# A change to a kernel

A Trainium2 kernel in raw Bass for eight cores. Each change is traced through the code before it is run; then its result is given, and at the end why.

## The inputs

From the reference program:

~~~python
kernel_name = 'mk_seq_postln_d1_jaxref_2048_f8dc83'
def setup_inputs(seed: int = 0):
    np.random.seed(seed)
    _w = jnp.asarray
    def _L0_attn_setup():
        import jax, jax.numpy as jnp
        import numpy as np
        H = 16
        QK_NOPE = 128
        QK_ROPE = 64
        QK_HEAD = 192
        V_HEAD = 128
        KV_LORA = 512
        Q_LORA = 1536
        HIDDEN = 2048
        ROPE_THETA = 500000.0
        EPS = 1e-06
        def _rms_norm(x, w, eps=EPS):
            var = jnp.mean(x * x, axis=-1, keepdims=True)
            return w * (x * jax.lax.rsqrt(var + eps))
        def _rotate_half(x):
            d = x.shape[-1] // 2
            return jnp.concatenate([-x[..., d:], x[..., :d]], axis=-1)
        def _rope_cos_sin(T, dim, theta, dtype):
            inv_freq = 1.0 / theta ** (jnp.arange(0, dim, 2, dtype=jnp.float32) / dim)
            t = jnp.arange(T, dtype=jnp.float32)
            freqs = jnp.outer(t, inv_freq)
            emb = jnp.concatenate([freqs, freqs], axis=-1)
            return (jnp.cos(emb).astype(dtype), jnp.sin(emb).astype(dtype))
        def _apply_rope_interleave(q, k, cos, sin):
            def deint(x):
                return jnp.concatenate([x[..., 0::2], x[..., 1::2]], axis=-1)
            q, k = (deint(q), deint(k))
            cos = cos[None, None]
            sin = sin[None, None]
            q_e = q * cos + _rotate_half(q) * sin
            k_e = k * cos + _rotate_half(k) * sin
            return (q_e, k_e)
        key = jax.random.key(seed)
        ks = jax.random.split(key, 8)
        s = 0.02
        B, T = (2, 2048)
        return {'x': jax.random.normal(ks[0], (B, T, HIDDEN), jnp.float32), 'q_a_w': jax.random.normal(ks[1], (HIDDEN, Q_LORA), jnp.float32) * s, 'q_a_ln_w': jnp.ones((Q_LORA,), jnp.float32), 'q_b_w': jax.random.normal(ks[2], (Q_LORA, H * QK_HEAD), jnp.float32) * s, 'kv_a_w': jax.random.normal(ks[3], (HIDDEN, KV_LORA + QK_ROPE), jnp.float32) * s, 'kv_a_ln_w': jnp.ones((KV_LORA,), jnp.float32), 'kv_b_w': jax.random.normal(ks[4], (KV_LORA, H * (QK_NOPE + V_HEAD)), jnp.float32) * s, 'o_w': jax.random.normal(ks[5], (H * V_HEAD, HIDDEN), jnp.float32) * s}
    _L0_attn_in = _L0_attn_setup()
    def _L0_ffn_setup():
        import jax, jax.numpy as jnp
        import numpy as np
        B, T, D, F, E, K = (2, 1024, 2048, 768, 16, 2)
        key = jax.random.key(seed)
        k0, k1, k2, k3, k4 = jax.random.split(key, 5)
        scale = 0.02
        return {'x': jax.random.normal(k0, (B, T, D), dtype=jnp.float32), 'router_w': jax.random.normal(k1, (D, E), dtype=jnp.float32) * scale, 'gate_w': jax.random.normal(k2, (E, D, F), dtype=jnp.float32) * scale, 'up_w': jax.random.normal(k3, (E, D, F), dtype=jnp.float32) * scale, 'down_w': jax.random.normal(k4, (E, F, D), dtype=jnp.float32) * scale}
    _L0_ffn_in = _L0_ffn_setup()
    _d = {
        "L0_attn_x": _L0_attn_in["x"],
        "L0_attn_q_a_w": _L0_attn_in["q_a_w"],
        "L0_attn_q_a_ln_w": _L0_attn_in["q_a_ln_w"],
        "L0_attn_q_b_w": _L0_attn_in["q_b_w"],
        "L0_attn_kv_a_w": _L0_attn_in["kv_a_w"],
        "L0_attn_kv_a_ln_w": _L0_attn_in["kv_a_ln_w"],
        "L0_attn_kv_b_w": _L0_attn_in["kv_b_w"],
        "L0_attn_o_w": _L0_attn_in["o_w"],
        "L0_ffn_router_w": _L0_ffn_in["router_w"],
        "L0_ffn_gate_w": _L0_ffn_in["gate_w"],
        "L0_ffn_up_w": _L0_ffn_in["up_w"],
        "L0_ffn_down_w": _L0_ffn_in["down_w"],
    }
    _x0 = _d["L0_attn_x"]
    _d["L0_attn_x"] = jax.random.normal(jax.random.fold_in(jax.random.key(seed), 1), (8, 2048, 2048), dtype=_x0.dtype)
    del _x0
    return _d
~~~

## The kernel

This version passes the check below. Parts that the changes do not touch are left out, as marked.

~~~python
import contextlib
import numpy as np
import ml_dtypes
import concourse.bass as bass
import concourse.mybir as mybir
from concourse.alu_op_type import AluOpType as ALU
from concourse.bass_utils import run_bass_kernel_spmd
F32 = mybir.dt.float32
BF16 = mybir.dt.bfloat16
U32 = mybir.dt.uint32
AF = mybir.ActivationFunctionType
AX = mybir.AxisListType
H = 16
KV_LORA = 512
Q_LORA = 1536
D = 2048
E = 16
FF = 768
T = 2048
# ... lines 20 to 31 left out
NPR = H // 2
NTT = T // 512
NRT = T // 128
def _deint():
    return np.concatenate([np.arange(0, 64, 2), np.arange(1, 64, 2)])
def host_prep(inputs):
    d = {}
    cols = np.arange(H * 192).reshape(H, 192)
    qbp = np.concatenate([cols[:, :128].reshape(-1),
                          cols[:, 128:][:, _deint()].reshape(-1)])
    cols = np.arange(H * 256).reshape(H, 256)
# ... lines 43 to 108 left out
def fence(eng, inst, sem, n):
    inst.then_inc(sem, 1)
    eng.wait_ge(sem, n)
# ... lines 112 to 116 left out
        return nc.dram_tensor(name, shape, dt, kind="ExternalInput").ap()
    def dscr(name, shape, dt):
        return nc.dram_tensor(name, shape, dt, kind="Internal").ap()
    C.x = din("x", [T, D], F32)
    C.qa_w = din("qa_w", [NQAC, 128, NDC * 128], F32)
    C.pair_w = din("pair_w", [NPR, 128, NQAC * 384 + NKVC * 512], F32)
    C.kva_w = din("kva_w", [128, 5 * 2048], F32)
    C.o_w = din("o_w", [4, 128, NDC * 512], F32)
    C.r_w = din("r_w", [128, NDC * E], F32)
    C.gate_w = din("gate_w", [E, NFF, 128, NDC * 128], F32)
    C.up_w = din("up_w", [E, NFF, 128, NDC * 128], F32)
    C.down_w = din("down_w", [E, 4, 128, NFF * 512], F32)
    C.qa_ln = din("qa_ln", [128, NQAC], F32)
    C.kva_ln = din("kva_ln", [128, NKVC], F32)
    C.c_cos = din("c_cos", [128, T], F32)
    C.c_sin = din("c_sin", [128, T], F32)
    C.c_mask = din("c_mask", [128, 128], BF16)
    C.c_half = din("c_half", [128, 256], BF16)
    C.c_ident_bf = din("c_ident_bf", [128, 128], BF16)
    C.c_ones_bf = din("c_ones_bf", [128, 128], BF16)
    C.c_ltri = din("c_ltri", [128, 128], BF16)
    C.c_erow = din("c_erow", [128, E], F32)
    C.d_ow = dscr("d_ow", [4, 128, NDC * 512], BF16)
    C.d_ot = dscr("d_ot", [NTT, 128, H * 512], BF16)
    C.d_y1bf = dscr("d_y1bf", [T, D], BF16)
    C.d_expout = dscr("d_expout", [E * CAP + 128, D], BF16)
    C.out = nc.dram_tensor("out", [T, D], F32, kind="ExternalOutput").ap()
def stage_front(nc, C, st):
    sb = lambda n, s, dt: st.enter_context(nc.sbuf_tensor(n, s, dt))
    ps = lambda n, s, dt: st.enter_context(nc.psum_tensor(n, s, dt))
# ... lines 147 to 150 left out
    sqb = sb("f_sqb", [128, 2, 512], BF16)
    rstd = sb("f_rstd", [128, 2, 512], F32)
# ... lines 153 to 162 left out
    sem = lambda n: C.semaphore(nc, "f_" + n)
# ... lines 164 to 167 left out
    s_tr, s_te, s_mm, s_ev, s_sq, s_st = (sem("transposed"), sem("transposed_ev"), sem("group"), sem("group_ev"),
# ... lines 169 to 175 left out
    with nc.Block() as blk:
        @blk.sync
        def _(sy):
            for dst, src in [(C.ident_bf, C.c_ident_bf), (C.ones_bf, C.c_ones_bf), (C.half_t, C.c_half), (C.mask_t, C.c_mask),
                             (C.qa_ln_t, C.qa_ln), (C.kva_ln_t, C.kva_ln)]:
                sy.dma_start(dst[:], src[:]).then_inc(s_id if dst is C.ident_bf else s_cst, 16)
            for tt in range(NTT):
                if tt:
                    sy.wait_ge(s_rb, tt)
                sy.dma_start(cs[:, 0, :], C.c_cos[:, tt * 512:(tt + 1) * 512]).then_inc(s_cs, 16)
                sy.dma_start(cs[:, 1, :], C.c_sin[:, tt * 512:(tt + 1) * 512]).then_inc(s_cs, 16)
                sy.wait_ge(s_ev, tt * NG + ROPE + 1)
                rotate_half(sy, rtm, rp32, s_ro)
        @blk.gpsimd
        def _(gp):
# ... lines 191 to 215 left out
        def _(te):
# ... lines 217 to 227 left out
            def stat(tt, i):
# ... lines 229 to 236 left out
                te.wait_ge(s_sq, n + 1)
# ... lines 238 to 254 left out
            for tt in range(NTT):
                te.wait_ge(s_te, 8 * (tt + 1))
                for i in range(NG):
# ... lines 258 to 262 left out
                    if i == 8:
# ... lines 264 to 266 left out
                        te.matmul(p_r[:], C.half_t[:, 0:128], sqr[:], start=True, stop=True).then_inc(s_pk, 1)
# ... lines 268 to 272 left out
        def _(se):
            def root(p, n, k, width, s_done, c):
                se.wait_ge(s_st, n)
                fence(se, se.activation(rstd[:, k, :], p[:], AF.Ln, scale=1.0 / width, bias=C.eps_rms[:]), s_ln, c)
                se.activation(rstd[:, k, :], rstd[:, k, :], AF.Exp, scale=-0.5).then_inc(s_done, 1)
# ... lines 278 to 302 left out
            se.wait_ge(s_nq, NTT - 1)
            root(p_q, 16 * NTT, 1, Q_LORA, s_rq, 2 * NTT)
        @blk.vector
        def _(ve):
# ... lines 307 to 328 left out
            for tt in range(NTT):
                t0 = tt * 512
                for i in range(NG):
                    if i != ROPE:
# ... lines 333 to 337 left out
                        ve.tensor_tensor(sqb[:, n % 2, :], C.B[:, c:c + 512], C.B[:, c:c + 512],
                                         ALU.mult).then_inc(s_sq, 1)
# ... lines 340 to 344 left out
                    if i == 6:
# ... lines 346 to 353 left out
                        ve.tensor_tensor(sqr[:], rpb[:], rpb[:], ALU.mult).then_inc(s_s6, 1)
                    if i == 9:
                        ve.wait_ge(s_pk, tt + 1)
                        ve.tensor_reduce(krm[:, tt:tt + 1], p_r[:], AX.X, ALU.max).then_inc(s_k2, 1)
# ... lines 358 to 363 left out
            for f in range(NQAC):
                norm_q(NTT - 1, f)
            ve.wait_ge(s_k2, NTT)
            ve.tensor_reduce(C.krmax[:], krm[:], AX.X, ALU.max)
class Fence:
    def __init__(self, eng, sem):
        self.eng, self.sem, self.n = eng, sem, 0
    def __call__(self, inst):
# ... lines 372 to 379 stand in the diff
NU = 4 * len(UNITS)
STEPS = [(q, hh, kt) for q in range(NTT) for hh in range(2) for kt in range(4 * q + 4)]
NS = len(STEPS)
LAST = [i for i, (q, hh, kt) in enumerate(STEPS) if kt == 4 * q + 3]
TOTAL = sum(LENGTH[UNITS[u % 12][0]] for u in range(NU))
FILL = [sum(LENGTH[UNITS[w % 12][0]] for w in range(u)) * (NS - 6) // TOTAL for u in range(NU)]
def units_at(p, s):
    if p + 1 >= NPR:
        return []
    return [u for u in range(NU) if FILL[u] == s]
def ots_at(p, s):
    r = [(p, i) for i in range(8) if LAST[i] + 3 == s]
# ... lines 392 to 414 stand in the diff
    WQR, WKN, WKV, WP = NQAC * 256, NQAC * 384, NQAC * 384 + NKVC * 256, NQAC * 384 + NKVC * 512
    VW = 132
# ... lines 417 to 421 left out
    qr = [sb("qr0", [128, T], BF16), sb("qr1", [128, T], BF16)]
    v = [sb("v0", [128, 2, NRT, VW], BF16), sb("v1", [128, 2, NRT, VW], BF16)]
# ... lines 424 to 432 stand in the diff
    rz = sb("rz", [128, 4], F32)
    ob = sb("ob", [128, 2 * 512], BF16)
    ot = sb("ot", [128, 4 * 512], BF16)
    p_s = [ps("p_s%d" % i, [128, 512], F32) for i in range(2)]
# ... lines 437 to 453 stand in the diff
            def load(n):
                if n >= 2:
                    gp.wait_ge(s_gm, 28 * (n - 1))
                gp.dma_start(pw[n % 2][:, 0:WP], C.pair_w[n]).then_inc(s_w[n % 2], 16)
            load(1)
            gp.dma_start(C.rwt[:], C.r_w[:]).then_inc(C.s_rw, 16)
            for n in range(NPR):
                for tt in range(4):
                    tb = slice(tt * 512, tt * 512 + 512)
                    for u in UNITS:
                        if u not in SQUARE:
                            continue
                        k = SQUARE[u]
# ... lines 467 to 474 stand in the diff
                        else:
                            gp.wait_ge(s_gf, n * 28 + tt * 7 + GROUP[u] + 1)
                            src = kT[n % 2][:, hb] if u[0] == "K" else qT[n % 2][:, hb]
                        gp.tensor_tensor(d, src, src, ALU.mult).then_inc(s_sq, 1)
                if n + 2 < NPR:
                    load(n + 2)
                if n < 4:
                    gp.dma_start(C.d_ow[n], C.o_w[n]).then_inc(s_oc[n], 16)
            for dc in range(4):
                gp.wait_ge(s_oc[dc], 16)
            gp.wait_ge(s_gm, 28 * NPR)
            for dc in range(4):
# ... lines 487 to 492 stand in the diff
                w, t0 = pw[n % 2], tt * 512
                if (kind, hh) in GROUP:
                    g = n * 28 + tt * 7 + GROUP[kind, hh]
# ... lines 496 to 515 left out
                    else:
                        for r in range(2):
                            t1 = KVN + t0 + hh * 256 + r * 128
# ... lines 519 to 521 left out
                                              start=(c == 0), stop=(c == NKVC - 1))
                    m.then_inc(s_gm, 1)
# ... lines 524 to 545 stand in the diff
                    te.wait_ge(s_gf, 28 * (p + 1))
                    te.wait_ge(s_rr, 4 * (p + 1))
# ... lines 548 to 552 left out
                te.matmul(out, kT[p % 2][:, hh * T + kt * 128: hh * T + (kt + 1) * 128],
# ... lines 554 to 560 left out
            def av(g):
                p, (q, hh, kt) = g // NS, STEPS[g % NS]
                te.wait_ge(s_ex, g + 1)
                k = p * 8 + 2 * q + hh
                if kt == 0 and k:
                    te.wait_ge(s_n, 2 * k - 1)
                for b in range(max(kt - 4 * q, 0), 4):
                    m = te.matmul(p_a[(2 * k + b // 2) % 3][:, b % 2, :], eT[:, (g % 4) * 512 + b * 128:(g % 4) * 512 + (b + 1) * 128],
                                  v[p % 2][:, hh, kt, 0:129], start=(kt == 0 and b % 2 == 0),
# ... lines 570 to 585 stand in the diff
                for s in range(NS):
                    g = p * NS + s
                    for o in ots_at(p, s):
# ... lines 589 to 594 stand in the diff
            out_transposed(NPR - 1, 7)
        @blk.scalar
# ... lines 597 to 603 stand in the diff
            bound(0)
            for g in range(NPR * NS):
                p, (q, hh, kt) = g // NS, STEPS[g % NS]
                if g % NS == NS - 1 and p + 1 < NPR:
                    bound(p + 1)
                se.wait_ge(s_s, g + 1)
                if g >= 4:
                    se.wait_ge(s_av, g - 3)
                j = max(kt - 4 * q, 0) * 128
                se.activation(eT[:, (g % 4) * 512 + j:(g % 4 + 1) * 512], p_s[g % 2][:, j:512], AF.Exp,
                              bias=mneg[:, (p % 2) * 2 + hh:(p % 2) * 2 + hh + 1]).then_inc(s_ex, 1)
        @blk.vector
        def _(ve):
            step = Fence(ve, s_b)
            def unit(n, u):
                kind, hh = UNITS[u % 12]
                tt = u // 12
                t0 = tt * 512
                if u == 0 and n >= 2:
                    ve.wait_ge(s_av, NS * (n - 1))
                if (kind, hh) in GROUP:
# ... lines 625 to 628 left out
                    if kind == "R":
                        i = ve.tensor_scalar(r32[:], pg[:], SCALE, None, ALU.mult)
                    elif kind == "Q":
                        i = ve.tensor_scalar(qT[n % 2][:, hb], pg[:], SCALE, None, ALU.mult)
                    elif kind == "K":
                        i = ve.tensor_copy(kT[n % 2][:, hb], pg[:])
                    else:
                        k0 = tt * 4 + hh * 2
# ... lines 637 to 644 stand in the diff
                    ve.tensor_tensor(rtmp[:], rtmp[:], sinT[:, t0:t0 + 512], ALU.mult)
# ... lines 646 to 668 stand in the diff
                ve.wait_ge(s_z, 2 * k + b + 1)
                o = (i % 2) * 512 + b * 256
                ve.tensor_tensor(ob[:, o:o + 256].rearrange("p (a d) -> p a d", a=2), pa[:, :, 0:128],
# ... lines 672 to 685 stand in the diff
                    q, hh, kt = STEPS[s]
                    for o in ots_at(p, s):
# ... lines 688 to 693 stand in the diff
            out_transposed(NPR - 1, 7)
        @blk.sync
        def _(sy):
            for tt in range(NTT):
                tb = slice(tt * 512, (tt + 1) * 512)
# ... lines 699 to 702 left out
            def rows_moved(n, u):
                tt = u // 12
                if UNITS[u % 12][0] == "R":
                    if n * 4 + tt:
                        sy.wait_ge(s_rr, n * 4 + tt)
# ... lines 708 to 714 stand in the diff
                if (p, i) == (NPR - 1, 1):
                    sy.wait_ge(s_oo[0], 16 * (2 * p + 1))
                    sy.wait_ge(s_oo[1], 16 * (2 * p + 1))
                    sy.wait_ge(s_av, p * NS)
                    sy.dma_start(C.KQ0[:], C.d_ot[0]).then_inc(C.s_ot[0], 16)
            for u in range(NU):
                rows_moved(0, u)
            for p in range(NPR):
# ... lines 723 to 728 left out
            for i in range(4):
                sy.wait_ge(s_oo[i], 16 * NPR * 2)
NG = 4
def load_gu(C, gp, i):
    e, f = i // NFF, i % NFF
    gp.dma_start(C.gu[:, i % NG, 0:D], C.gate_w[e, f]).then_inc(C.s_gu[i % NG], 16)
    gp.dma_start(C.gu[:, i % NG, D:2 * D], C.up_w[e, f]).then_inc(C.s_gu[i % NG], 16)
def stage_oproj(nc, C, st):
    sb = lambda n, s, dt: st.enter_context(nc.sbuf_tensor(n, s, dt))
    ps = lambda n, s, dt: st.enter_context(nc.psum_tensor(n, s, dt))
# ... lines 739 to 743 left out
    bst = sb("bst", [128, 4, 6], F32)
    mv = sb("mv", [128, 2], F32)
    rstd = sb("rstd", [128, 1], F32)
    sd = sb("sd", [128, 1], F32)
# ... lines 748 to 766 left out
    p_o = [ps("p_o%d" % i, [128, 512], F32) for i in range(4)]
# ... lines 768 to 771 left out
    sem = lambda n: C.semaphore(nc, "op_" + n)
    s_iota, s_ls = sem("iota"), sem("listed")
    s_ot, s_xr = C.s_ot, [sem("x%d" % i) for i in range(3)]
    s_op, s_or, s_ag, s_rs, s_y1 = sem("oproj"), sem("resid"), sem("stats"), sem("rstd"), sem("y1")
# ... lines 776 to 778 left out
    s_sg, s_v, s_sd = sem("sigmoid"), sem("ve_step"), sem("std")
    with nc.Block() as blk:
        @blk.sync
        def _(sy):
            for rt in range(2):
                sy.dma_start(xr[:, rt, :], C.x[rt * 128:(rt + 1) * 128, :]).then_inc(s_xr[rt], 16)
            sy.dma_start(otq[1][:], C.d_ot[1]).then_inc(s_ot[1], 16)
            for rt in range(NRT):
                if rt + 2 < NRT:
                    if rt >= 1:
                        sy.wait_ge(s_y1, rt)
                    r = rt + 2
                    sy.dma_start(xr[:, r % 3, :], C.x[r * 128:(r + 1) * 128, :]).then_inc(s_xr[r % 3], 16)
                sy.wait_ge(s_y1, rt + 1)
                sy.dma_start(C.d_y1bf[rt * 128:(rt + 1) * 128, :], y1[:, rt % 3, :]).then_inc(s_ys[rt % 3], 16)
                if rt in (3, 7):
                    q = rt // 4 + 2
                    sy.wait_ge(s_op, 4 * (rt + 1))
                    sy.dma_start(otq[q % 2][:], C.d_ot[q]).then_inc(s_ot[q % 2], 16)
            for i in range(3):
                sy.wait_ge(s_ys[i], 16 * ((NRT - i + 2) // 3))
        @blk.gpsimd
        def _(gp):
            gp.iota(pcol[:], [[0, 1]], base=0, channel_multiplier=1,
                    allow_small_or_imprecise_dtypes=True).then_inc(s_iota, 1)
            gp.iota(row_n[:], [[1, 128]], base=1, channel_multiplier=0,
                    allow_small_or_imprecise_dtypes=True).then_inc(s_iota, 1)
            gp.iota(col_n[:], [[1, E * 4]], base=0, channel_multiplier=0,
                    allow_small_or_imprecise_dtypes=True).then_inc(s_iota, 1)
            for i in range(NG):
                load_gu(C, gp, i)
            gp.dma_start(C.dw0[:].rearrange("p (s w) -> p s w", s=4),
                         C.down_w[0].rearrange("s p w -> p s w")).then_inc(C.s_dw[0], 16)
        @blk.tensor
        def _(te):
# ... lines 814 to 839 left out
            def slots(rt):
# ... lines 841 to 844 left out
                te.matmul(p_c, C.ones_bf[:], isum[:, rt % 3, :], start=False, stop=True).then_inc(s_sl, 1)
            def lists(rt):
                te.wait_ge(s_au, rt + 1)
                for k in range(2):
                    m = te.matmul(p_g[:], ohl[:, rt % 2, k, :], ohh[:, rt % 2, k, :], start=(rt == 0 and k == 0),
                                  stop=(rt == NRT - 1 and k == 1))
                m.then_inc(s_ls, 1)
            te.wait_ge(C.s_rc, 32)
            te.wait_ge(C.s_rw, 16)
            for rt in range(NRT):
                if rt % 4 == 0:
                    te.wait_ge(s_ot[rt // 4 % 2], 16 * (rt // 8 + 1))
                for dc in range(4):
                    if rt == 0:
                        te.wait_ge(C.s_ow[dc], 16)
                    oproj(rt, dc)
                    if dc == 1 and rt >= 1:
                        transposed(rt - 1, 0)
                    if dc == 2 and rt >= 1:
                        transposed(rt - 1, 1)
                    if dc == 2 and rt >= 2:
# ... lines 866 to 877 stand in the diff
            lists(NRT - 1)
        @blk.scalar
        def _(se):
            for rt in range(NRT + 1):
                for g in range(2 if rt else 0):
                    i = rt * 2 - 2 + g
                    se.wait_ge(s_yt, i + 1)
                    if rt >= 3 and g == 0:
                        se.wait_ge(s_lg, rt - 2)
                    se.activation(y1T[:, (rt - 1) % 2, g * 1024:(g + 1) * 1024], p_t[i % 2][:].rearrange("p c t -> p (c t)"),
                                  AF.Copy).then_inc(s_ye, 1)
                if rt < NRT:
                    se.wait_ge(s_ag, rt + 1)
                    se.activation(sd[:], mv[:, 1:2], AF.Sqrt, bias=C.eps_ln[:]).then_inc(s_sd, 1)
            se.wait_ge(s_in, NRT)
            se.activation(wsig[:], dm[:], AF.Sigmoid).then_inc(s_sg, 1)
        @blk.vector
        def _(ve):
            step = Fence(ve, s_v)
            def norm(rt):
                x3 = xr[:, rt % 3, :]
                ve.wait_ge(s_xr[rt % 3], 16 * (rt // 3 + 1))
                for dc in range(4):
                    b = x3[:, dc * 512:(dc + 1) * 512]
                    ve.wait_ge(s_op, rt * 4 + dc + 1)
# ... lines 903 to 905 left out
                ve.bn_aggr(mv[:], bst[:]).then_inc(s_ag, 1)
                ve.wait_ge(s_sd, rt + 1)
# ... lines 908 to 911 left out
                ve.tensor_scalar(y1[:, rt % 3, :], x3, mv[:, 0:1], rstd[:], ALU.subtract,
                                 op1=ALU.mult).then_inc(s_y1, 1)
            def choose(rt):
# ... lines 915 to 925 left out
                ve.tensor_tensor(isum[:, (rt + 1) % 3, :], isum[:, rt % 3, :], ind[:, rt % 3, :],
                                 ALU.add).then_inc(s_in, 1)
# ... lines 928 to 963 left out
            ve.wait_ge(s_ls, NRT)
# ... lines 965 to 968 left out
            tw = C.tw[:].rearrange("p (r k) -> p r k", k=2)
            ve.tensor_copy(tw[:, :, 0], wsig[:])
            ve.tensor_scalar(tw[:, :, 1], wsig[:], -1.0, 1.0, ALU.mult, op1=ALU.add)
def stage_moe(nc, C, st):
    sb = lambda n, s, dt: st.enter_context(nc.sbuf_tensor(n, s, dt))
    ps = lambda n, s, dt: st.enter_context(nc.psum_tensor(n, s, dt))
# ... lines 975 to 985 left out
    sem = lambda n: C.semaphore(nc, "mo_" + n)
# ... lines 987 to 994 left out
    with nc.Block() as blk:
        @blk.sync
        def _(sy):
            for n in range(E * 4):
                sy.wait_ge(s_de, 4 * n + 4)
                sy.dma_start(C.d_expout[n * 128:(n + 1) * 128, :], stg[:, n % 3, :]).then_inc(s_st[n % 3], 16)
            for k in range(3):
                sy.wait_ge(s_st[k], 16 * ((E * 4 - k + 2) // 3))
        @blk.gpsimd
        def _(gp):
# ... lines 1005 to 1032 left out
        def _(te):
# ... lines 1034 to 1082 left out
        def _(se):
            def evacuated(e, k):
                if e >= E:
                    return
                b, half = k // 2, k % 2
                n = e * 8 + k
                se.wait_ge(s_xt, n + 1)
                if k == 0 and e >= 2:
                    se.wait_ge(s_u, (e - 1) * NFF)
                se.activation(xT[:, e % 2, half * 8:half * 8 + 8, b * 128:(b + 1) * 128], pt[n % 2][:],
                              AF.Copy).then_inc(s_xe[n % 2], 1)
            se.activation(sgb[:, 0, 0:1], C.eps_ln[:], AF.Silu)
            for k in range(0, 8, 2):
                evacuated(0, k)
            for e in range(E):
                for f in range(NFF):
                    i = e * NFF + f
                    se.wait_ge(s_g, i + 1)
                    if i >= 2:
                        se.wait_ge(s_h, i - 1)
                    se.activation(sgb[:, f % 2, :], pg[f % 2][:], AF.Silu).then_inc(s_si, 1)
                    for k in AFTER[f]:
                        evacuated(e + 1, k)
        @blk.vector
        def _(ve):
            ve.memset(zrow[:], 0.0).then_inc(s_zr, 1)
            for k in range(1, 8, 2):
                ve.wait_ge(s_xt, k + 1)
                ve.tensor_copy(xT[:, 0, 8:16, k // 2 * 128:(k // 2 + 1) * 128], pt[1][:]).then_inc(s_xe[1], 1)
            for e in range(E):
                for f in range(NFF):
                    i = e * NFF + f
                    ve.wait_ge(s_si, i + 1)
                    ve.wait_ge(s_u, i + 1)
                    if e >= 2 and f == 0:
                        ve.wait_ge(s_d, (e - 1) * 16)
                    ve.tensor_tensor(hT[:, e % 2, f, :], sgb[:, f % 2, :], pu[f % 2][:], ALU.mult).then_inc(s_h, 1)
                for m4 in range(4):
                    n = e * 4 + m4
                    if n >= 3:
                        ve.wait_ge(s_st[n % 3], 16 * (n // 3))
                    for ds in range(4):
                        ve.wait_ge(s_d, 4 * n + ds + 1)
# ... lines 1126 to 1149 stand in the diff
        def _(gp):
            gp.reg_mov(breg_e, E * CAP + 127)
# ... lines 1152 to 1158 stand in the diff
                                          bounds_check=breg_e, oob_is_err=False).then_inc(s_r[p], 16)
        @blk.sync
# ... lines 1161 to 1213 stand in the diff
    declare(nc, C)
    with contextlib.ExitStack() as st:
        sb = lambda n, s, dt: st.enter_context(nc.sbuf_tensor(n, s, dt))
        C.ident_bf = sb("ident_bf", [128, 128], BF16)
        C.ones_bf = sb("ones_bf", [128, 128], BF16)
        C.mask_t = sb("mask_t", [128, 128], BF16)
        C.half_t = sb("half_t", [128, 256], BF16)
        C.qa_ln_t = sb("qa_ln_t", [128, NQAC], F32)
        C.kva_ln_t = sb("kva_ln_t", [128, NKVC], F32)
        C.st_sum, C.st_sumsq = sb("st_sum", [128, 1], F32), sb("st_sumsq", [128, 1], F32)
        C.st_mu, C.st_var = sb("st_mu", [128, 1], F32), sb("st_var", [128, 1], F32)
        C.st_tmp, C.st_rstd = sb("st_tmp", [128, 1], F32), sb("st_rstd", [128, 1], F32)
        C.eps_rms, C.eps_ln = sb("eps_rms", [128, 1], F32), sb("eps_ln", [128, 1], F32)
        C.rwt = sb("rwt", [128, NDC * E], BF16)
        C.ltri_t = sb("ltri_t", [128, 128], BF16)
        C.erow_t = sb("erow_t", [128, E], F32)
        C.gidx = sb("gidx", [128, E * 4], U32)
        C.krmax = sb("krmax", [128, 1], F32)
        C.tsrc = sb("tsrc", [128, 2 * NRT], U32)
        C.tw = sb("tw", [128, 2 * NRT], F32)
        late = contextlib.ExitStack()
        with contextlib.ExitStack() as mid:
            C.B = mid.enter_context(nc.sbuf_tensor("B", [128, 16 * T], BF16))
            with contextlib.ExitStack() as inner:
# ... lines 1238 to 1246 left out
                C.s_ot = [C.semaphore(nc, "ot%d" % i) for i in range(2)]
# ... lines 1248 to 1273 left out
~~~

## The check

Each version is built for the chip and then run in the instruction-level simulator with its race detector on. The run must end, and the outputs must be finite and agree with the reference within bounds. A version can fail by a data race, a semaphore race, a deadlock, NaN or inf, wrong values, a read of memory that it has not written, or a refusal by the build. The simulator fills memory that was never written with NaN and refuses most reads of bytes that still belong to an earlier tile. The race detector takes semaphore waits and drains, with what follows from them, as order. Queue order serves between TensorE's matmuls and transposes, except in the row-tile case below; on another engine it does not order a compute instruction's write after an earlier compute instruction's read, whatever the distance. It also counts as data races, when nothing orders them, two engines on one PSUM bank and 32-partition quadrant, reads included; two matmuls from different row tiles of one tiling mode into one bank and quadrant; and two Pool instructions in which different Q7 cores both read or both write the same 16 partitions, the cores being counted from each operand's start partition. A wait on an engine's compute instruction covers its earlier compute instructions. Most reads of SBUF or PSUM bytes last written under another tensor's name are refused, padding included.

## Change 1, to the kernel above

~~~diff
--- before.py
+++ after.py
@@ -372,8 +372,8 @@
         self.n += 1
         inst.then_inc(self.sem, 1)
         self.eng.wait_ge(self.sem, self.n)
-UNITS = [("K", 0), ("K", 1), ("R", 0), ("Q", 0), ("KN", 0), ("RR", 0), ("KN", 1), ("Q", 1), ("V", 0), ("V", 1),
-         ("QN", 0), ("QN", 1)]
+UNITS = [("K", 0), ("K", 1), ("R", 0), ("KN", 0), ("Q", 0), ("RR", 0), ("KN", 1), ("Q", 1), ("V", 0), ("QN", 0),
+         ("V", 1), ("QN", 1)]
 GROUP = {("K", 0): 0, ("K", 1): 1, ("R", 0): 2, ("Q", 0): 3, ("Q", 1): 4, ("V", 0): 5, ("V", 1): 6}
 SQUARE = {("K", 0): 0, ("K", 1): 1, ("Q", 0): 2, ("RR", 0): 3, ("Q", 1): 4}
 LENGTH = {"R": 12, "Q": 12, "K": 4, "V": 4, "RR": 0, "KN": 1, "QN": 2}
@@ -392,23 +392,6 @@
     if p and s == LAST[7] + 3 - NS:
         r = [(p - 1, 7)] + r
     return r
-def misc_counts():
-    m, t = 0, {}
-    for u in range(NU):
-        if UNITS[u % 12][0] in ("KN", "QN"):
-            t["u", 0, u] = m
-            m += 1
-    for p in range(NPR):
-        for s in range(NS):
-            for o in ots_at(p, s):
-                t["o", o[0], o[1]] = m
-                m += 1
-            for u in units_at(p, s):
-                if UNITS[u % 12][0] in ("KN", "QN"):
-                    t["u", p + 1, u] = m
-                    m += 1
-    t["o", NPR - 1, 7] = m
-    return t
 def stage_attention(nc, C, st):
     sb = lambda n, s, dt: st.enter_context(nc.sbuf_tensor(n, s, dt))
     ps = lambda n, s, dt: st.enter_context(nc.psum_tensor(n, s, dt))
@@ -424,9 +407,10 @@
     sq = sb("sq", [128, 10 * 512], BF16)
     r32 = sb("r32", [128, 512], F32)
     rtmp = sb("rtmp", [128, 512], F32)
-    kmx = sb("kmx", [128, 2, NTT], F32)
-    qmx = sb("qmx", [128, 2, NTT], F32)
-    bnd = sb("bnd", [128, 6], F32)
+    mx4 = sb("mx4", [128, 4], BF16)
+    mx1 = sb("mx1", [4, 1], F32)
+    mxd = sb("mxd", [4, 4], BF16)
+    bnd = sb("bnd", [128, 4], F32)
     root = sb("root", [128, 2], F32)
     mneg = sb("mneg", [128, 4], F32)
     eT = sb("eT", [128, 4 * 512], BF16)
@@ -437,17 +421,20 @@
     p_a = [ps("p_a%d" % i, [128, 2, 129], F32) for i in range(3)]
     p_g = [ps("p_g0", [128, 512], F32), ps("p_g1", [128, 512], F32)]
     p_m = ps("p_m", [128, 512], F32)
+    p_sum, p_row, p_all = p_m[:, 0:128], p_m[0:4, 128:192].bitcast(BF16), p_m[:, 192:196]
+    p_o = p_m[:, 256:512].bitcast(BF16)
     sem = lambda n: C.semaphore(nc, "at_" + n)
     s_cs = [sem("cos_sin%d" % i) for i in range(NTT)]
     s_w = [C.s_w[0], C.s_w[1]]
     s_gm, s_gf, s_sh = sem("group"), sem("group_read"), sem("rows_moved")
-    s_ms, s_mf = sem("shared"), sem("shared_read")
+    s_ms, s_mf = sem("out_transposed"), sem("out_read")
+    s_q2, s_mx, s_mr, s_md, s_ma = (sem("squares_summed"), sem("largest"), sem("largest_row"), sem("largest_diag"),
+                                    sem("largest_all"))
     s_rm, s_rr, s_sq, s_b = sem("rope_mul"), sem("rope"), sem("squared"), sem("bound_step")
     s_b2, s_bl = sem("bound_square"), sem("bound_root")
     s_s, s_ex, s_av, s_z, s_n = sem("scores"), sem("exp"), sem("av"), sem("z"), sem("normed")
     s_oo = [sem("out%d" % i) for i in range(4)]
     s_oc = [sem("ow_cast%d" % i) for i in range(4)]
-    misc = misc_counts()
     with nc.Block() as blk:
         @blk.gpsimd
         def _(gp):
@@ -467,8 +454,7 @@
                         d = sq[:, ((tt % 2) * 5 + k) * 512:((tt % 2) * 5 + k + 1) * 512]
                         hb = slice(u[1] * T + tt * 512, u[1] * T + tt * 512 + 512)
                         if k == 0 and n * 4 + tt >= 2:
-                            n_, t_ = (n * 4 + tt - 2) // 4, (n * 4 + tt - 2) % 4
-                            gp.wait_ge(s_ms, misc["u", n_, t_ * 12 + 11] + 1)
+                            gp.wait_ge(s_q2, n * 4 + tt - 1)
                         if u[0] == "RR":
                             gp.wait_ge(s_rr, n * 4 + tt + 1)
                             src = qr[n % 2][:, tb]
@@ -487,6 +473,12 @@
                 gp.dma_start(C.B[:, dc * 8192:(dc + 1) * 8192], C.d_ow[dc]).then_inc(C.s_ow[dc], 16)
         @blk.tensor
         def _(te):
+            reads = {"out": 0, "bound": 0}
+            def bank_free():
+                if reads["out"]:
+                    te.wait_ge(s_mf, reads["out"])
+                if reads["bound"]:
+                    te.wait_ge(s_b2, reads["bound"])
             def unit(n, u):
                 kind, hh = UNITS[u % 12]
                 tt = u // 12
@@ -524,22 +516,30 @@
                     return
                 if kind == "RR":
                     return
-                k = misc["u", n, u]
-                if k:
-                    te.wait_ge(s_mf, k)
-                a = (tt % 2) * 5
                 q0 = n * 20 + tt * 5
-                sqt = lambda i: sq[:, (a + i) * 512:(a + i + 1) * 512]
-                if kind == "KN":
-                    i = SQUARE["K", hh]
-                    te.wait_ge(s_sq, q0 + i + 1)
-                    m = te.matmul(p_m[:], C.ones_bf[:], sqt(i), start=True, stop=True)
-                else:
-                    i = SQUARE["Q", hh]
-                    te.wait_ge(s_sq, q0 + max(i, SQUARE["RR", 0]) + 1)
-                    te.matmul(p_m[:], C.ones_bf[:], sqt(i), start=True, stop=False)
-                    m = te.matmul(p_m[:], C.half_t[:, hh * 128:(hh + 1) * 128], sqt(SQUARE["RR", 0]), start=False, stop=True)
-                m.then_inc(s_ms, 1)
+                i = SQUARE["K" if kind == "KN" else "Q", hh]
+                j = (n % 2) * 64 + (0 if kind == "KN" else 32) + hh * 16 + tt * 4
+                sqb = lambda i, b: sq[:, ((tt % 2) * 5 + i) * 512 + b * 128:((tt % 2) * 5 + i) * 512 + (b + 1) * 128]
+                bank_free()
+                te.wait_ge(s_sq, q0 + (i if kind == "KN" else max(i, SQUARE["RR", 0])) + 1)
+                for b in range(4):
+                    m = te.matmul(p_sum[:, j + b:j + b + 1], sqb(i, b), C.ones_bf[:, 0:1], start=True,
+                                  stop=(kind == "KN"), skip_group_check=True)
+                    if kind == "QN":
+                        m = te.matmul(p_sum[:, j + b:j + b + 1], sqb(SQUARE["RR", 0], b),
+                                      C.half_t[:, hh * 128:hh * 128 + 1], start=False, stop=True,
+                                      skip_group_check=True)
+                if (kind, hh) == ("QN", 1):
+                    m.then_inc(s_q2, 1)
+            def largest_row(n):
+                bank_free()
+                te.wait_ge(s_mx, n + 1)
+                te.transpose(p_row, mx4[:], C.ident_bf[:]).then_inc(s_mr, 1)
+            def largest_all(n):
+                te.wait_ge(s_md, n + 1)
+                te.matmul(p_all, C.ones_bf[0:4, :], mxd[:], start=True, stop=True,
+                          skip_group_check=True).then_inc(s_ma, 1)
+                reads["bound"] += 1
             def scores(g):
                 p, (q, hh, kt) = g // NS, STEPS[g % NS]
                 if g % NS == 0:
@@ -570,16 +570,18 @@
                                   stop=(kt == 4 * q + b), skip_group_check=True)
                 m.then_inc(s_av, 1)
             def out_transposed(p, i):
-                k = misc["o", p, i]
-                te.wait_ge(s_mf, k)
-                te.wait_ge(s_n, 2 * (p * 8 + i) + 2)
+                k = p * 8 + i
+                bank_free()
+                te.wait_ge(s_n, 2 * k + 2)
                 o = (i % 2) * 512
                 for b in range(4):
-                    m = te.matmul(p_m[:, b * 128:(b + 1) * 128], ob[:, o + b * 128: o + (b + 1) * 128],
-                                  C.ident_bf[:], start=True, stop=True, skip_group_check=True)
+                    m = te.transpose(p_o[:, b * 128:(b + 1) * 128], ob[:, o + b * 128: o + (b + 1) * 128], C.ident_bf[:])
                 m.then_inc(s_ms, 1)
+                reads["out"] += 1
             for u in range(NU):
                 unit(0, u)
+            largest_row(0)
+            largest_all(0)
             scores(0)
             scores(1)
             for p in range(NPR):
@@ -589,6 +591,10 @@
                         out_transposed(*o)
                     for u in units_at(p, s):
                         unit(p + 1, u)
+                    if s == NS - 4 and p + 1 < NPR:
+                        largest_row(p + 1)
+                    if s == NS - 3 and p + 1 < NPR:
+                        largest_all(p + 1)
                     if g + 2 < NPR * NS:
                         scores(g + 2)
                     av(g)
@@ -597,7 +603,7 @@
         def _(se):
             def bound(n):
                 se.wait_ge(s_b2, n + 1)
-                fence(se, se.activation(root[:], bnd[:, 4:6], AF.Ln), s_bl, 3 * n + 1)
+                fence(se, se.activation(root[:], bnd[:, 2:4], AF.Ln), s_bl, 3 * n + 1)
                 fence(se, se.activation(root[:], root[:], AF.Exp, scale=0.5), s_bl, 3 * n + 2)
                 fence(se, se.activation(mneg[:, (n % 2) * 2:(n % 2) * 2 + 2], root[:], AF.Copy, scale=-1.0),
                       s_bl, 3 * n + 3)
@@ -637,8 +643,7 @@
                         i = ve.tensor_copy(v[n % 2][:, :, k0:k0 + 2, 0:128].rearrange("p h r d -> p r h d"),
                                            pg[:].rearrange("p (r h d) -> p r h d", r=2, h=2))
                     i.then_inc(s_gf, 1)
-                    return
-                if kind == "RR":
+                elif kind == "RR":
                     if n == 0:
                         ve.wait_ge(s_cs[tt], 32)
                     ve.wait_ge(s_sh, 64 * (n * 4 + tt + 1))
@@ -646,23 +651,27 @@
                     ve.tensor_tensor(r32[:], r32[:], cosT[:, t0:t0 + 512], ALU.mult).then_inc(s_rm, 1)
                     ve.wait_ge(s_rm, n * 4 + tt + 1)
                     ve.tensor_tensor(qr[n % 2][:, t0:t0 + 512], r32[:], rtmp[:], ALU.add).then_inc(s_rr, 1)
-                else:
-                    k = misc["u", n, u]
-                    ve.wait_ge(s_ms, k + 1)
-                    mx = kmx if kind == "KN" else qmx
-                    ve.tensor_reduce(mx[:, hh, tt:tt + 1], p_m[:], AX.X, ALU.max).then_inc(s_mf, 1)
-                    if u == NU - 1:
-                        ve.wait_ge(s_mf, k + 1)
-                        if n:
-                            ve.wait_ge(s_bl, 3 * n)
-                        ve.tensor_reduce(bnd[:, 0:2], kmx[:], AX.X, ALU.max)
-                        step(ve.tensor_reduce(bnd[:, 2:4], qmx[:], AX.X, ALU.max))
-                        step(ve.tensor_scalar(bnd[:, 0:2], bnd[:, 0:2], C.krmax[:], None, ALU.add))
-                        ve.tensor_tensor(bnd[:, 4:6], bnd[:, 0:2], bnd[:, 2:4], ALU.mult).then_inc(s_b2, 1)
+            def largest(n):
+                ve.wait_ge(s_q2, 4 * (n + 1))
+                if n:
+                    ve.wait_ge(s_mr, n)
+                j = (n % 2) * 64
+                ve.tensor_reduce(mx4[:], p_sum[:, j:j + 64].rearrange("p (a b) -> p a b", a=4), AX.X,
+                                 ALU.max).then_inc(s_mx, 1)
+            def largest_diag(n):
+                ve.wait_ge(s_mr, n + 1)
+                step(ve.tensor_reduce(mx1[:], p_row, AX.X, ALU.max))
+                ve.tensor_scalar(mxd[:], C.ident_bf[0:4, 0:4], mx1[:], None, ALU.mult).then_inc(s_md, 1)
+            def bound(n):
+                ve.wait_ge(s_ma, n + 1)
+                if n:
+                    ve.wait_ge(s_bl, 3 * n)
+                step(ve.tensor_scalar(bnd[:, 0:2], p_all[:, 0:2], C.krmax[:], None, ALU.add))
+                ve.tensor_tensor(bnd[:, 2:4], bnd[:, 0:2], p_all[:, 2:4], ALU.mult).then_inc(s_b2, 1)
             def normed(p, i, b):
                 k = p * 8 + i
                 if b == 0 and k >= 2:
-                    ve.wait_ge(s_ms, misc["o", (k - 2) // 8, (k - 2) % 8] + 1)
+                    ve.wait_ge(s_ms, k - 1)
                 z = rz[:, b * 2:b * 2 + 2]
                 pa = p_a[(2 * k + b) % 3]
                 ve.reciprocal(z, pa[:, :, 128:129].rearrange("p a o -> p (a o)")).then_inc(s_z, 1)
@@ -672,14 +681,17 @@
                                  z.unsqueeze(2).to_broadcast([128, 2, 128]), ALU.mult).then_inc(s_n, 1)
             def out_transposed(p, i):
                 k = p * 8 + i
-                ve.wait_ge(s_ms, misc["o", p, i] + 1)
+                ve.wait_ge(s_ms, k + 1)
                 if k >= 4:
                     ve.wait_ge(s_oo[i % 4], 16 * (k // 4))
-                ve.tensor_copy(ot[:, (i % 4) * 512:(i % 4 + 1) * 512], p_m[:]).then_inc(s_mf, 1)
+                ve.tensor_copy(ot[:, (i % 4) * 512:(i % 4 + 1) * 512], p_o).then_inc(s_mf, 1)
             for vv in v:
                 ve.memset(vv[:, :, :, 128:129], 1.0)
             for u in range(NU):
                 unit(0, u)
+            largest(0)
+            largest_diag(0)
+            bound(0)
             for p in range(NPR):
                 for s in range(NS):
                     g = p * NS + s
@@ -688,6 +700,12 @@
                         out_transposed(*o)
                     for u in units_at(p, s):
                         unit(p + 1, u)
+                    if s == NS - 5 and p + 1 < NPR:
+                        largest(p + 1)
+                    if s == NS - 4 and p + 1 < NPR:
+                        largest_diag(p + 1)
+                    if s == NS - 3 and p + 1 < NPR:
+                        bound(p + 1)
                     if kt - 4 * q in (1, 3):
                         ve.wait_ge(s_av, g + 1)
                         normed(p, 2 * q + hh, (kt - 4 * q) // 2)
@@ -708,7 +726,7 @@
                     sy.wait_ge(s_gf, n * 28 + tt * 7 + GROUP["R", 0] + 1)
                     rotate_half(sy, rtmp, r32, s_sh)
             def stored(p, i):
-                sy.wait_ge(s_mf, misc["o", p, i] + 1)
+                sy.wait_ge(s_mf, p * 8 + i + 1)
                 h = 2 * p + i % 2
                 sy.dma_start(C.d_ot[i // 2, :, h * 512:(h + 1) * 512],
                              ot[:, (i % 4) * 512:(i % 4 + 1) * 512]).then_inc(s_oo[i % 4], 16)
@@ -866,12 +884,13 @@
                         slots(rt - 2)
                     if dc == 3 and rt >= 1:
                         logits(rt - 1)
-                    if dc == 0 and rt >= 3:
-                        lists(rt - 3)
+                    if dc == 0 and rt >= 4:
+                        lists(rt - 4)
             transposed(NRT - 1, 0)
             transposed(NRT - 1, 1)
             slots(NRT - 2)
             logits(NRT - 1)
+            lists(NRT - 4)
             lists(NRT - 3)
             slots(NRT - 1)
             lists(NRT - 2)
@@ -1126,24 +1145,29 @@
                         ve.tensor_copy(stg[:, n % 3, ds * 512:(ds + 1) * 512], pd[ds % 2][:]).then_inc(s_de, 1)
 def stage_combine(nc, C, st):
     sb = lambda n, s, dt: st.enter_context(nc.sbuf_tensor(n, s, dt))
-    NB = 3
+    ps = lambda n, s, dt: st.enter_context(nc.psum_tensor(n, s, dt))
+    NB, NO = 6, 3
     ra = sb("ra", [128, NB, D], BF16)
     rb = sb("rb", [128, NB, D], BF16)
     y1r = sb("y1r", [128, NB, D], BF16)
-    acc = sb("acc", [128, NB, D], F32)
-    y2 = sb("y2", [128, NB, D], F32)
+    y2 = sb("y2", [128, NO, D], F32)
+    wres = sb("wres", [128, 2 * NRT], F32)
+    wbf = sb("wbf", [128, 2 * NRT], BF16)
+    wp = sb("wp", [128, 3, 2 * NRT], F32)
+    dg = sb("dg", [128, 2, 6, 128], BF16)
     bst = sb("c_bst", [128, 4, 6], F32)
-    mv = sb("c_mv", [128, NB, 2], F32)
+    mv = sb("c_mv", [128, 2, 2], F32)
     sd = sb("c_sd", [128, 1], F32)
-    rstd = sb("c_rstd", [128, NB], F32)
-    nmr = sb("c_nmr", [128, NB], F32)
+    rstd = sb("c_rstd", [128, 2], F32)
+    nmr = sb("c_nmr", [128, 2], F32)
+    p_y = [[ps("c_y%d_%d" % (k, j), [128, 512], F32) for j in range(4)] for k in range(2)]
     sem = lambda n: C.semaphore(nc, "co_" + n)
     s_a = [sem("rowA%d" % i) for i in range(NB)]
     s_b = [sem("rowB%d" % i) for i in range(NB)]
     s_y = [sem("y1_%d" % i) for i in range(NB)]
-    s_o = [sem("out%d" % i) for i in range(NB)]
-    s_m1, s_m2, s_ag, s_sd, s_rs, s_y2, s_v = (sem("mix"), sem("acc"), sem("stats"), sem("std"), sem("rstd"),
-                                               sem("y2"), sem("ve_step"))
+    s_o = [sem("out%d" % i) for i in range(NO)]
+    s_dg, s_m, s_ag, s_sd, s_rs, s_y2, s_v = (sem("diagonals"), sem("sums"), sem("stats"), sem("std"), sem("rstd"),
+                                              sem("y2"), sem("ve_step"))
     breg_e = nc.gpsimd.alloc_register()
     with nc.Block() as blk:
         @blk.gpsimd
@@ -1152,7 +1176,7 @@
             for rt in range(NRT):
                 p = rt % NB
                 if rt >= NB:
-                    gp.wait_ge(s_m2, rt - NB + 1)
+                    gp.wait_ge(s_m, 4 * (rt - NB + 1))
                 for k, (row, s_r) in enumerate(((ra, s_a), (rb, s_b))):
                     gp.indirect_dma_start(row[:, p, :], None, C.d_expout[:],
                                           bass.IndirectOffsetOnAxis(ap=C.tsrc[:, rt * 2 + k:rt * 2 + k + 1], axis=0),
@@ -1161,53 +1185,81 @@
         def _(sy):
             def load(rt):
                 if rt >= NB:
-                    sy.wait_ge(s_m1, rt - NB + 1)
+                    sy.wait_ge(s_m, 4 * (rt - NB + 1))
                 sy.dma_start(y1r[:, rt % NB, :], C.d_y1bf[rt * 128:(rt + 1) * 128, :]).then_inc(s_y[rt % NB], 16)
-            load(0)
-            load(1)
+            for rt in range(NB - 1):
+                load(rt)
             for rt in range(NRT):
-                if rt + 2 < NRT:
-                    load(rt + 2)
-                sy.wait_ge(s_y2, rt + 1)
-                sy.dma_start(C.out[rt * 128:(rt + 1) * 128, :], y2[:, rt % NB, :]).then_inc(s_o[rt % NB], 16)
-            for p in range(NB):
-                sy.wait_ge(s_o[p], 16 * ((NRT - p + NB - 1) // NB))
+                if rt + NB - 1 < NRT:
+                    load(rt + NB - 1)
+                for j in range(2):
+                    sy.wait_ge(s_y2, 4 * rt + 2 * j + 2)
+                    sy.dma_start(C.out[rt * 128:(rt + 1) * 128, j * 1024:(j + 1) * 1024],
+                                 y2[:, rt % NO, j * 1024:(j + 1) * 1024]).then_inc(s_o[rt % NO], 16)
+            for p in range(NO):
+                sy.wait_ge(s_o[p], 32 * ((NRT - p + NO - 1) // NO))
+        @blk.tensor
+        def _(te):
+            for rt in range(NRT):
+                p, n = rt % NB, rt // NB + 1
+                te.wait_ge(s_dg, rt + 1)
+                te.wait_ge(s_y[p], 16 * n)
+                te.wait_ge(s_a[p], 16 * n)
+                te.wait_ge(s_b[p], 16 * n)
+                for j in range(4):
+                    if rt >= 2:
+                        te.wait_ge(s_y2, 4 * (rt - 2) + j + 1)
+                    out, cols = p_y[rt % 2][j][:], slice(j * 512, (j + 1) * 512)
+                    te.matmul(out, C.ident_bf[:], y1r[:, p, cols], start=True, stop=False)
+                    for i in range(6):
+                        row = (ra, rb)[i // 3]
+                        m = te.matmul(out, dg[:, rt % 2, i, :], row[:, p, cols], start=False, stop=(i == 5))
+                    m.then_inc(s_m, 1)
         @blk.vector
         def _(ve):
             step = Fence(ve, s_v)
+            def diagonals(rt):
+                if rt >= 2:
+                    ve.wait_ge(s_m, 4 * (rt - 1))
+                for i in range(6):
+                    k = rt * 2 + i // 3
+                    m = ve.tensor_scalar(dg[:, rt % 2, i, :], C.ident_bf[:], wp[:, i % 3, k:k + 1], None, ALU.mult)
+                m.then_inc(s_dg, 1)
+            step(ve.tensor_copy(wbf[:], C.tw[:]))
+            step(ve.tensor_copy(wp[:, 0, :], wbf[:]))
+            step(ve.tensor_tensor(wres[:], C.tw[:], wp[:, 0, :], ALU.subtract))
+            step(ve.tensor_copy(wbf[:], wres[:]))
+            step(ve.tensor_copy(wp[:, 1, :], wbf[:]))
+            step(ve.tensor_tensor(wp[:, 2, :], wres[:], wp[:, 1, :], ALU.subtract))
+            diagonals(0)
+            diagonals(1)
             for rt in range(NRT):
-                p = rt % NB
-                n = rt // NB + 1
-                ve.wait_ge(s_a[p], 16 * n)
-                ve.wait_ge(s_y[p], 16 * n)
-                if rt >= NB:
-                    ve.wait_ge(s_y2, rt - NB + 1)
-                fence(ve, ve.scalar_tensor_tensor(acc[:, p, :], ra[:, p, :], C.tw[:, rt * 2:rt * 2 + 1], y1r[:, p, :],
-                                                  ALU.mult, ALU.add), s_m1, rt + 1)
-                ve.wait_ge(s_b[p], 16 * n)
-                fence(ve, ve.scalar_tensor_tensor(acc[:, p, :], rb[:, p, :], C.tw[:, rt * 2 + 1:rt * 2 + 2],
-                                                  acc[:, p, :], ALU.mult, ALU.add), s_m2, rt + 1)
+                q = rt % 2
                 for j in range(4):
-                    i = ve.bn_stats(bst[:, j, :], acc[:, p, j * 512:(j + 1) * 512])
+                    ve.wait_ge(s_m, 4 * rt + j + 1)
+                    i = ve.bn_stats(bst[:, j, :], p_y[q][j][:])
                 step(i)
-                ve.bn_aggr(mv[:, p, :], bst[:]).then_inc(s_ag, 1)
+                ve.bn_aggr(mv[:, q, :], bst[:]).then_inc(s_ag, 1)
+                if rt + 2 < NRT:
+                    diagonals(rt + 2)
                 ve.wait_ge(s_sd, rt + 1)
-                step(ve.reciprocal(rstd[:, p:p + 1], sd[:]))
-                ve.scalar_tensor_tensor(nmr[:, p:p + 1], mv[:, p, 0:1], -1.0, rstd[:, p:p + 1], ALU.mult,
+                step(ve.reciprocal(rstd[:, q:q + 1], sd[:]))
+                ve.scalar_tensor_tensor(nmr[:, q:q + 1], mv[:, q, 0:1], -1.0, rstd[:, q:q + 1], ALU.mult,
                                         ALU.mult).then_inc(s_rs, 1)
         @blk.scalar
         def _(se):
             for rt in range(NRT):
-                p = rt % NB
+                q = rt % 2
                 se.wait_ge(s_ag, rt + 1)
                 if rt:
                     se.wait_ge(s_rs, rt)
-                se.activation(sd[:], mv[:, p, 1:2], AF.Sqrt, bias=C.eps_ln[:]).then_inc(s_sd, 1)
+                se.activation(sd[:], mv[:, q, 1:2], AF.Sqrt, bias=C.eps_ln[:]).then_inc(s_sd, 1)
                 se.wait_ge(s_rs, rt + 1)
-                if rt >= NB:
-                    se.wait_ge(s_o[p], 16 * (rt // NB))
-                se.activation(y2[:, p, :], acc[:, p, :], AF.Identity, scale=rstd[:, p:p + 1],
-                              bias=nmr[:, p:p + 1]).then_inc(s_y2, 1)
+                if rt >= NO:
+                    se.wait_ge(s_o[rt % NO], 32 * (rt // NO))
+                for j in range(4):
+                    se.activation(y2[:, rt % NO, j * 512:(j + 1) * 512], p_y[q][j][:], AF.Identity,
+                                  scale=rstd[:, q:q + 1], bias=nmr[:, q:q + 1]).then_inc(s_y2, 1)
 def build():
     nc = bass.Bass("TRN2", target_bir_lowering=False)
     C = Ctx()
~~~

### Trace

1. The diff in order.
 - `UNITS`: KN0 moves ahead of Q0, QN0 ahead of V1.
 - `misc_counts` and its counters go; `s_ms`/`s_mf` now count output transposes only.
 - `kmx`, `qmx` give way to `mx4`, `mx1`, `mxd`; `bnd` shrinks to 4 columns. `p_m` is cut into `p_sum`, `p_row`, `p_all`, `p_o`, with new `s_q2`, `s_mx`, `s_mr`, `s_md`, `s_ma`.
 - gpsimd reuse of `sq` waits on `s_q2`.
 - TensorE: one-column sums, `bank_free`, `largest_row`, `largest_all`, bf16 transposes.
 - VectorE: `largest`, `largest_diag`, `bound`; scalar reads `bnd[:, 2:4]`; sync `stored` is renumbered.
 - oproj: `lists(rt - 3)` becomes `lists(rt - 4)`, plus one tail call.
 - combine: mixing moves to TensorE with diagonals `dg` and eight PSUM tensors `p_y`; NB=6, NO=3.

2. Unit order. Groups still come as K0, K1, R, Q0, Q1, V0, V1 (0..6), squares as K0, K1, Q0, RR, Q1 (0..4). KN0 waits `s_sq` q0+1, QN0 q0+4, QN1 q0+5, all satisfied by Pool's order. `s_q2` rises once per 512-token tile at QN1; tile m=2 waits 1, m=31 waits 30, so tile m-2 has been read. That count fits.

3. Layout. `p_sum` is fp32 columns 0..127, `p_row` 128..191 as 128 bf16 columns, `p_all` 192..195, `p_o` 256..511 as 512 bf16. No overlap. j reaches 64+32+16+12+3=127. In `rearrange(... a=4)`, a is K0, K1, Q0, Q1, with 16 token blocks each. `sqb` as stationary against one ones column gives per-token sums.

4. Does `start=True` in a shared bank spoil a sum? The Trainium skill's PSUM page says it clears bits of the whole bank and quadrants, not data. KN is one matmul. QN follows its `start=True` at once with `start=False` on the same column, with no other start between, so it adds. The transposes come when no group is open; 128 unit-step bf16 columns make aligned pairs. Numbers stand.

5. Can VectorE read `p_m` while TensorE writes the bank? NS=80; LAST+3 gives outputs at s=6, 10, 18, 26, 38, 50, 66, and 2 of the next pair. TOTAL=232, so the last unit has FILL 230*74//232=73. VectorE's `largest` is at s=75 after `s_q2`; TensorE's next bank write is `largest_row` at 76, which waits `s_mx`. `largest_diag` reads after `s_mr`; `largest_all` waits `s_md`, set after the stepped reduce. `bound` reads after `s_ma`; the next write calls `bank_free`, which waits `s_b2`. Output copies are guarded by `s_mf` through `reads["out"]`; `largest_all` lacks `bank_free`, but no output lies between 76 and 77. In the prologue the same chain runs without outputs. The bank is closed on every side.

6. Is there a cycle? TensorE at 76 needs VectorE at 75; VectorE's only `s_av` waits here are at 77 and 79. At 77 `largest_all` precedes `av(77)`, and VectorE runs `bound` before its wait for it. Scalar's `bound(p+1)` is at 79. VectorE's `3 * n` wait needs bound n-1, long done. No cycle.

7. Removed VectorE waits on shared sums: did they order `r32`? R of tile t+1 overwrites `r32` read by the RR add of tile t. TensorE's QN0 of tile t waits `s_sq`, Pool's RR square waits `s_rr`, and R's group comes later on TensorE. The VectorE wait for that group is in a left-out line, but R's result cannot be taken from `pg` without it. `ob` reuse waits `s_ms` k-1, meaning output k-2 done. `rz` of k, b=1: `out_transposed(k-1)` waits `s_n` 2k before `av(LAST[k])`, which VectorE waits on. Those orders survive.

8. New small buffers. `mx4` rewrite waits `s_mr` n. `mx1` rewrite follows `s_mr` n+1, after TensorE's `s_md` wait. `mxd` rewrite follows `s_ma`. `bnd` rewrite follows `s_bl`. ones[0:4].T @ mxd broadcasts the four maxima, so `p_all` holds K0, K1, Q0, Q1. Rounding `mx4` to bf16 only shifts a softmax offset, which cancels. A bf16 destination on a max reduce sums nothing.

9. `largest_all` has K=4, a smaller row extent than the others. Is it unordered with K=128 writes? It is fenced by `s_mr`/`s_md` before and `s_b2` after, so queue order is not needed.

10. `lists`. rt=4..15 calls 0..11, the tail calls 12, 13, 14, 15: all sixteen in order, first start at 0. Could the two-deep `ohl` lock up? If its writer waits for lists(j-2), that is at tile j+2, dc 0, ahead of `slots(j)` at dc 2 on which the position depends. In the tail, lists 12 and 13 precede `slots(15)`. The one-hot writer is left out; the printed order shows no cycle.

11. Combine space: `ra`, `rb`, `y1r` 72 KiB, `y2` 24, `dg` 3, against 84 before: growth about 15 KiB. `p_y` takes exactly 8 banks. `C.tw` was written in an earlier block.

12. Combine values. `wp` holds hi, mid, remainder, each step fenced. Six diagonals per tile pair i//3 with `ra`/`rb`; identity adds `y1r`. One start and one stop per bank. The weight is near fp32 accuracy.

13. Combine order. `dg` slot rt%2 is rewritten after `s_m` 4(rt+1), tile rt consumed. `p_y` at rt=2, j=0 waits `s_y2` 1; at 15, j=3 waits 56. ACT reads come after `s_rs`, hence after `bn_stats`; TensorE waits ACT. `bst`, `mv`, `sd`, `rstd`, `nmr` rewrites follow `s_sd` or `s_rs` through ACT's later instruction. `y2` slot at rt=3 waits `s_o` 32, two DMAs of 16. Final waits are 192, 160, 160: six, five, five tiles. Row slots at rt=6 wait `s_m` 4.

14. Combine cycle? Sync before storing tile rt waits `s_m` 4*rt, tile rt-1, which needs `s_y2` of rt-3, needing a store of rt-6. `diagonals(rt + 2)` needs only tile rt. It moves forward.

15. No fault was found. The riskiest new access is VectorE reading `p_sum` in a bank shared with sums and transposes; `te.wait_ge(s_mx, n + 1)` and `bank_free` close it. Remaining doubt lies in left-out lines and in builder checks on the bf16 reduce. The forecast is a pass.

Verdict before the run: it passes the check (chance of passing: 83 in 100).

### Result

The version passed the check. It also gave the right result on a Trainium2 chip.

## Why change 1 passed

A near version failed with a data race:

~~~text
PsumBankConflict: PSUM bank conflict (core 0): DVE READ(p_m) and the earlier PE WRITE(p_m) both use PSUM bank 7, partitions 0-31, and nothing orders them: the earlier instruction is PE instruction #1819 and engine DVE is only synchronized with PE instructions through #1815.
Prior Instruction I-3216 :  PE Matmult out=[dt.float32@p_m_set+67:[[512, 128], [1, 1]]] in=[dt.bfloat16@ones_bf_set:[[128, 128], [1, 1]], dt.bfloat16@sq_set+384:[[5120, 128], [1, 128]]] start_tensor_calc=True stop_tensor_calc=True tile_size=(128, 128) tile_position=(0, 0) 
[cut]
~~~

From that version to this one:

~~~diff
--- before.py
+++ after.py
@@ -474,4 +474,10 @@
         @blk.tensor
         def _(te):
+            reads = {"out": 0, "bound": 0}
+            def bank_free():
+                if reads["out"]:
+                    te.wait_ge(s_mf, reads["out"])
+                if reads["bound"]:
+                    te.wait_ge(s_b2, reads["bound"])
             def unit(n, u):
                 kind, hh = UNITS[u % 12]
@@ -515,7 +521,6 @@
                 j = (n % 2) * 64 + (0 if kind == "KN" else 32) + hh * 16 + tt * 4
                 sqb = lambda i, b: sq[:, ((tt % 2) * 5 + i) * 512 + b * 128:((tt % 2) * 5 + i) * 512 + (b + 1) * 128]
+                bank_free()
                 te.wait_ge(s_sq, q0 + (i if kind == "KN" else max(i, SQUARE["RR", 0])) + 1)
-                if n >= 2 and tt == 0:
-                    te.wait_ge(s_mx, n - 1)
                 for b in range(4):
                     m = te.matmul(p_sum[:, j + b:j + b + 1], sqb(i, b), C.ones_bf[:, 0:1], start=True,
@@ -528,4 +533,5 @@
                     m.then_inc(s_q2, 1)
             def largest_row(n):
+                bank_free()
                 te.wait_ge(s_mx, n + 1)
                 te.transpose(p_row, mx4[:], C.ident_bf[:]).then_inc(s_mr, 1)
@@ -534,4 +540,5 @@
                 te.matmul(p_all, C.ones_bf[0:4, :], mxd[:], start=True, stop=True,
                           skip_group_check=True).then_inc(s_ma, 1)
+                reads["bound"] += 1
             def scores(g):
                 p, (q, hh, kt) = g // NS, STEPS[g % NS]
@@ -565,11 +572,11 @@
             def out_transposed(p, i):
                 k = p * 8 + i
+                bank_free()
                 te.wait_ge(s_n, 2 * k + 2)
-                if k:
-                    te.wait_ge(s_mf, k)
                 o = (i % 2) * 512
                 for b in range(4):
                     m = te.transpose(p_o[:, b * 128:(b + 1) * 128], ob[:, o + b * 128: o + (b + 1) * 128], C.ident_bf[:])
                 m.then_inc(s_ms, 1)
+                reads["out"] += 1
             for u in range(NU):
                 unit(0, u)
~~~

The weak place is PSUM bank 7, tensor `p_m`, which TensorE writes as `p_sum` while VectorE still copies `p_o` out of it. At s = 6 of pair 0, TensorE runs `out_transposed(0, 0)` (LAST[0] + 3 = 6) and then the next pair's first `KN` unit (20 * 74 // 232 = 6).

The near version's unit waited for its squares, and for `s_mx` only when n >= 2. Nothing held it behind the copy of `p_o`.

Its message fits this. `p_m_set+67` is 64 + 3, so n is odd (1 for the unit above), `KN`, hh = 0, tt = 0, b = 3; `sq_set+384` is b = 3 of square 0. VectorE was ordered only through PE #1815, and the conflict is at #1819, four later. That is likely the last of the four transposes (`s_ms`) followed by four one-column sums. The reader is not named beyond `p_m`; it is likely the `tensor_copy` from `p_o`.

Here `bank_free()` in `unit` waits `s_mf` to reach `reads["out"]`, which `out_transposed` raises to 1, so the sums start after the copy.

The deciding rule is that two engines may not use one bank and quadrant unordered, different columns included; the message and the Trainium skill's PSUM page agree. The change also gave the right result on a chip.

The trace in hindsight. Step 5 decided it: "Output copies are guarded by `s_mf` through `reads["out"]`". It listed the output at s = 6 but did not work out that the first `KN` unit also falls at s = 6. Step 15 named the `p_sum` reads as riskiest, while the near version broke at what is likely the `p_o` copy; it did cite `bank_free`, the line that matters.

Steps 7 and 10 leaned on left-out lines, the VectorE group wait and the one-hot writer. The pass settles these for the check, along with step 15's doubt about the bf16 reduce.

To carry over. When several uses are packed into one PSUM bank, list every TensorE write to that bank and check that each waits for the last other-engine read of any part of it, working out from the schedule which writes and reads share a step.
